# A change to a kernel

A Trainium2 kernel in Tile for eight cores. Each change is traced through the code before it is run; then its result is given, and at the end why.

## The inputs

From the reference program:

~~~python
kernel_name = 'mk_seq_preln_d1_jaxref_r4_333e51'
~~~

The reference program's inputs, by name, type and shape, before any split over the cores:

~~~text
L0_attn_u: bfloat16 [8, 1024, 256]
L0_attn_W_in: bfloat16 [2088, 256]
L0_attn_conv_w: bfloat16 [544, 1, 4]
L0_attn_conv_b: bfloat16 [544]
L0_attn_dt_bias: bfloat16 [8]
L0_attn_A_log: bfloat16 [8]
L0_attn_D_param: bfloat16 [8]
L0_attn_ln_gamma: bfloat16 [512]
L0_attn_ln_beta: bfloat16 [512]
L0_attn_W_gate: bfloat16 [512, 512]
L0_attn_b_gate: bfloat16 [512]
L0_attn_W_out: bfloat16 [256, 1024]
L0_ffn_W_fc: bfloat16 [1024, 256]
L0_ffn_ln_w: bfloat16 [1024]
L0_ffn_ln_b: bfloat16 [1024]
L0_ffn_W_proj: bfloat16 [256, 1024]
~~~

## The kernel

This version passes the check below.

~~~python
import contextlib
import concourse.bass as bass
from concourse import mybir
from concourse.kernels.custom_comms.operand import get_peer_info
from concourse.libnrt import ArmIdentity
BF = mybir.dt.bfloat16
F32 = mybir.dt.float32
ALU = mybir.AluOpType
AF = mybir.ActivationFunctionType
P = 128
T = 1024
NT = 8
D = 256
DI = 512
H = 8
N = 16
HID = 1024
PIECES = (2, 2, 1, 1, 1, 1)
def input_shard_spec():
    return {"L0_attn_u": (("core_a", "core_b", "hbm"), None, None)}
def kernel(tc, ins, outs):
    nc = tc.nc
    V, S, G, PE, SP = nc.vector, nc.scalar, nc.gpsimd, nc.tensor, nc.sync
    MM = PE.matmul
    u = ins["L0_attn_u"]
    W_in = ins["L0_attn_W_in"]
    conv_w = ins["L0_attn_conv_w"]
    conv_b = ins["L0_attn_conv_b"]
    out = outs[0]
    X = mybir.AxisListType.X
    with contextlib.ExitStack() as es:
        per = es.enter_context(tc.sbuf_pool(name="per", bufs=1))
        wk = es.enter_context(tc.sbuf_pool(name="wk", bufs=2))
        psm = es.enter_context(tc.psum_pool(name="psm", bufs=1))
        early = contextlib.ExitStack()
        pa = early.enter_context(tc.sbuf_pool(name="pa", bufs=1))
        wk3 = early.enter_context(tc.sbuf_pool(name="wk3", bufs=3))
        BANKS = {"g": 2, "x": 2, "y": 2, "s": 1, "t": 1}
        def bank(shape, dt, tag):
            return psm.tile(shape, dt, name=tag, bufs=BANKS[tag])
        def pt(name, shape, dt=BF):
            return per.tile(shape, dt, name=name)
        def pe_(name, shape, dt=BF):
            return pa.tile(shape, dt, name=name)
        def row(ap1d):
            return ap1d.unsqueeze(0).broadcast_to((P, ap1d.shape[0]))
        S.preload_act_table_set("natural_log_exp_and_others")
        U = pt("U", [P, NT, D])
        for q in range(4):
            SP.dma_start(out=U[:, q * 2:(q + 1) * 2, :], in_=u[0, q * 256:(q + 1) * 256, :].rearrange("(i p) d -> p i d", p=P))
        WbT = pe_("WbT", [P, 2, 48])
        SP.dma_start_transpose(out=WbT[:], in_=W_in[2040:2088, :])
        WxT = pe_("WxT", [P, 2, DI])
        SP.dma_start_transpose(out=WxT[:], in_=W_in[1536:2048, :])
        brow = pe_("brow", [P, 552])
        V.memset(brow[:].bitcast(F32), 0.0)
        S.dma_start(out=brow[0:1, 544:552], in_=ins["L0_attn_dt_bias"][:].unsqueeze(0))
        S.dma_start(out=brow[0:1, 0:544], in_=conv_b[:].unsqueeze(0))
        cwbc = pe_("cwbc", [P, 32, 4])
        S.dma_start(out=cwbc[:].rearrange("p c k -> p (c k)"), in_=row(conv_w[DI:DI + 32, 0, :].rearrange("c k -> (c k)")))
        alog = pt("alog", [P, H])
        S.dma_start(out=alog[:], in_=row(ins["L0_attn_A_log"][:]))
        cw = pe_("cw", [P, 4, 4])
        S.dma_start(out=cw[:], in_=conv_w[0:DI, 0, :].rearrange("(b p) k -> p b k", p=P))
        dpar = pt("dpar", [P, H])
        S.dma_start(out=dpar[:], in_=row(ins["L0_attn_D_param"][:]))
        WzT = pe_("WzT", [P, 2, 1024])
        SP.dma_start_transpose(out=WzT[:, :, DI:2 * DI], in_=W_in[DI:2 * DI, :])
        SP.dma_start_transpose(out=WzT[:, :, 0:DI], in_=W_in[0:DI, :])
        vr = pt("vr", [P, P])
        V.memset(vr[:].bitcast(F32), 0.0)
        r0 = 0
        for nm, n in (("L0_attn_ln_gamma", 4), ("L0_attn_ln_beta", 4), ("L0_attn_b_gate", 4), ("L0_ffn_ln_w", 8), ("L0_ffn_ln_b", 8)):
            SP.dma_start(out=vr[r0:r0 + n, :], in_=ins[nm][:].rearrange("(b p) -> b p", p=P))
            r0 += n
        WfT = pt("WfT", [P, 2, HID])
        SP.dma_start_transpose(out=WfT[:], in_=ins["L0_ffn_W_fc"][:, :])
        WpT = pt("WpT", [P, 8, D])
        SP.dma_start_transpose(out=WpT[:], in_=ins["L0_ffn_W_proj"][:, :])
        WgT = pt("WgT", [P, 4, DI])
        SP.dma_start_transpose(out=WgT[:], in_=ins["L0_attn_W_gate"][:, :])
        WoT = pt("WoT", [P, 8, D])
        SP.dma_start_transpose(out=WoT[:], in_=ins["L0_attn_W_out"][:, :])
        onesb = pt("onesb", [P, P])
        G.memset(onesb[:], 1.0)
        warm = bank([P, 4, P], F32, "g")
        for _ in range(20):
            MM(warm[:], onesb[:], onesb[:].unsqueeze(1).broadcast_to((P, 4, P)), start=True, stop=True)
        ident = pt("ident", [P, P])
        G.affine_select(ident[:], onesb[:], pattern=[[-1, P]], compare_op=ALU.is_equal, fill=0.0, base=0, channel_multiplier=1)
        epsb = pt("epsb", [P, 1], F32)
        G.memset(epsb[:], 1e-5)
        mhalf = pt("mhalf", [P, 4], F32)
        G.memset(mhalf[:], -0.5)
        zt = pt("zt", [P, 8])
        G.memset(zt[:].bitcast(F32), 0.0)
        onesf = pt("onesf", [P, P], F32)
        G.memset(onesf[:], 1.0)
        T80 = pe_("T80", [P, NT, 80])
        G.memset(T80[:].rearrange("p a b -> p (a b)").bitcast(F32), 0.0)
        tri = pe_("tri", [P, P], F32)
        G.affine_select(tri[:], onesf[:], pattern=[[1, P]], compare_op=ALU.is_ge, fill=0.0, base=0, channel_multiplier=-1)
        W4 = pe_("W4", [P, 2, 4, 32])
        hmask = pt("hmask", [P, H], F32)
        G.affine_select(hmask[:], onesf[:, 0:H], pattern=[[-N, H]], compare_op=ALU.is_ge, fill=0.0, base=0, channel_multiplier=1)
        G.affine_select(hmask[:], hmask[:], pattern=[[N, H]], compare_op=ALU.is_ge, fill=0.0, base=N - 1, channel_multiplier=-1)
        sel = []
        for nm, bases in (("selv", (0, 8)), ("selc", (64, 72))):
            parts = []
            for j, b0 in enumerate(bases):
                t = pt(f"{nm}{j}", [P, H], F32)
                G.affine_select(t[:], onesf[:, 0:H], pattern=[[-1, H]], compare_op=ALU.is_equal, fill=0.0, base=-b0, channel_multiplier=1)
                parts.append(t)
            G.tensor_tensor(parts[0][:], parts[0][:], parts[1][:], op=ALU.add)
            sel.append(parts[0])
        selv, selc = sel
        lsel = pt("lsel", [P, 2], F32)
        G.affine_select(lsel[:, 0:1], onesf[:, 0:1], pattern=[[0, 1]], compare_op=ALU.is_ge, fill=0.0, base=-64, channel_multiplier=1)
        G.affine_select(lsel[:, 1:2], onesf[:, 0:1], pattern=[[0, 1]], compare_op=ALU.is_ge, fill=0.0, base=15, channel_multiplier=-1)
        BC80 = pe_("BC80", [P, 2, NT, 80])
        G.memset(BC80[:].rearrange("p a b c -> p (a b c)").bitcast(F32), 0.0)
        bmask = pe_("bmask", [P, H, 64])
        G.tensor_copy(bmask[:], hmask[:].unsqueeze(2).broadcast_to((P, H, 64)))
        dI = pe_("dI", [P, H, P])
        G.tensor_tensor(dI[:], ident[:].unsqueeze(1).broadcast_to((P, H, P)), dpar[:].unsqueeze(2).broadcast_to((P, H, P)), op=ALU.mult)
        xnT = pe_("xnT", [P, 2, 3 + T])
        mv1 = pt("mv1", [P, NT, 2], F32)
        lv1 = pt("lv1", [P, NT], F32)
        rs1 = pt("rs1", [P, NT], F32)
        nm1 = pt("nm1", [P, 4], F32)
        xpT = pe_("xpT", [P, 4, 3 + T])
        mlpT = pt("mlpT", [P, 4, T])
        x0T = mlpT
        cwf = pe_("cwf", [P, 4, 4], F32)
        diag = pe_("diag", [P, 4, 4, P])
        c3 = lambda name, dt=F32: per.tile([P, NT, H], dt, name=name)
        def mkdiag(lo_, hi_):
            for j in range(lo_, hi_):
                V.tensor_scalar(diag[:, j // 4, j % 4, :], ident[:], cwf[:, j // 4, j % 4:j % 4 + 1], None, op0=ALU.mult)
        def proj(wcol, Wt, hf, tag):
            pp = bank([P, 512], F32, tag)
            for dk in range(2):
                MM(pp[:], Wt[:, dk, wcol:wcol + P], xnT[:, dk, 3 + hf * 512:3 + (hf + 1) * 512], start=(dk == 0), stop=(dk == 1))
            return pp
        def xevac(b, hf, pp):
            with tc.issue_after(lins.ins):
                S.copy(xpT[:, b, 3 + hf * 512:3 + (hf + 1) * 512], pp[:])
        man = contextlib.ExitStack()
        man.enter_context(tc.manual_schedule(engines={mybir.EngineType.DVE, mybir.EngineType.Activation}))
        V.memset(xnT[:, :, 0:3], 0.0)
        V.memset(xpT[:, :, 0:3], 0.0)
        aneg = per.tile([P, H], F32, name="aneg")
        xns = []
        def stats(i):
            st = wk.tile([P, 6], F32, name="bnst", bufs=4)
            V.bn_stats(st[:], U[:, i, :])
            return st
        def lnexp(sl_):
            S.activation(lv1[:, sl_], mv1[:, sl_, 1], AF.Ln, bias=epsb[:])
            S.activation(rs1[:, sl_], lv1[:, sl_], AF.Exp, scale=-0.5)
        def norm_act(i):
            xn = wk.tile([P, D], BF, name="xn", bufs=6)
            S.activation(xn[:], U[:, i, :], AF.Identity, scale=rs1[:, i:i + 1], bias=nm1[:, i:i + 1])
            return xn
        def norm_dve(i):
            xn = wk.tile([P, D], BF, name="xn", bufs=6)
            V.tensor_scalar(xn[:], U[:, i, :], mv1[:, i, 0:1], rs1[:, i:i + 1], op0=ALU.subtract, op1=ALU.mult)
            return xn
        sts = []
        for i in range(NT):
            sts.append(stats(i))
            if i in (1, 2, 3):
                V.bn_aggr(mv1[:, i - 1, :], sts[i - 1][:])
            if i == 3:
                V.bn_aggr(mv1[:, 3, :], sts[3][:])
                lnexp(slice(0, 4))
            if i in (5, 6):
                V.bn_aggr(mv1[:, i - 1, :], sts[i - 1][:])
            if i == 5:
                V.scalar_tensor_tensor(nm1[:], mv1[:, 0:4, 0], -1.0, rs1[:, 0:4], op0=ALU.mult, op1=ALU.mult)
                xns = [norm_act(0), norm_act(1)]
        V.bn_aggr(mv1[:, 6, :], sts[6][:])
        V.bn_aggr(mv1[:, 7, :], sts[7][:])
        lnexp(slice(4, 8))
        xns += [norm_act(2), norm_dve(3)]
        def xpose(tp, ii, xn):
            for dk in range(2):
                PE.transpose(tp[:, dk, ii * P:(ii + 1) * P], xn[:, dk * P:(dk + 1) * P], ident[:])
        tps = [bank([P, 2, 512], BF, "x") for _ in range(2)]
        for ii in range(4):
            xpose(tps[0], ii, xns[ii])
        V.tensor_copy(cwf[:], cw[:])
        for ii in range(4):
            xpose(tps[1], ii, norm_dve(4 + ii))
        S.copy(xnT[:, :, 3:515], tps[0][:])
        for dk in range(2):
            V.tensor_tensor(W4[:, dk, :, :], WbT[:, dk, 8:40].unsqueeze(1).broadcast_to((P, 4, 32)),
                            cwbc[:].rearrange("p c k -> p k c"), op=ALU.mult)
        V.tensor_copy(xnT[:, :, 515:1027], tps[1][:])
        mkdiag(0, 4)
        dtp = bank([P, NT, H], F32, "s")
        for i in range(NT):
            MM(dtp[:, i, :], onesb[:], brow[:, 544:552], start=True, stop=False)
            for dk in range(2):
                MM(dtp[:, i, :], xnT[:, dk, i * P + 3:i * P + 3 + P], WbT[:, dk, 40:48], start=False, stop=(dk == 1))
        S.activation(aneg[:], alog[:], AF.Exp)
        dtx = dtp[:]
        ab = c3("ab")
        S.activation(ab[:], dtx, AF.Abs)
        mkdiag(4, 8)
        ee = c3("ee")
        S.activation(ee[:], ab[:], AF.Exp, scale=-1.0)
        sl = c3("sl")
        S.activation(sl[:], ee[:], AF.Ln, bias=1.0)
        dt = c3("dt")
        V.scalar_tensor_tensor(dt[:], dtx, 0.0, sl[:], op0=ALU.max, op1=ALU.add)
        a = c3("a")
        V.scalar_tensor_tensor(a[:], dt[:], -1.0, aneg[:].unsqueeze(1).broadcast_to((P, NT, H)), op0=ALU.mult, op1=ALU.mult)
        dtc = c3("dtc")
        V.tensor_scalar(dtc[:], dt[:], 1e-19, None, op0=ALU.max)
        lnd = c3("lnd")
        S.activation(lnd[:], dtc[:], AF.Ln)
        mkdiag(8, 10)
        cump = bank([P, 2, NT * H], F32, "y")
        MM(cump[:, 0, :], tri[:], a[:].rearrange("p c h -> p (c h)"), start=True, stop=True)
        MM(cump[:, 1, :], onesf[:], a[:].rearrange("p c h -> p (c h)"), start=True, stop=True)
        cum = cump[:, 0, :].rearrange("p (c h) -> p c h", h=H)
        tot = cump[:, 1, :].rearrange("p (c h) -> p c h", h=H)
        wv = c3("wv")
        V.tensor_tensor(wv[:], lnd[:], cum, op=ALU.subtract)
        V.tensor_copy(T80[:, :, 0:8], cum)
        V.tensor_copy(T80[:, :, 64:72], wv[:])
        V.tensor_tensor(T80[:, :, 8:16], cum, T80[:, :, 0:8], op=ALU.subtract)
        V.tensor_tensor(T80[:, :, 72:80], wv[:], T80[:, :, 64:72], op=ALU.subtract)
        hlp = bank([80, T], BF, "t")
        for c in range(NT):
            PE.transpose(hlp[:, c * P:(c + 1) * P], T80[:, c, :], ident[:])
        we = c3("we")
        V.tensor_tensor(we[:], wv[:], tot, op=ALU.add)
        tsel = c3("tsel")
        V.tensor_tensor(tsel[:], tot, hmask[:].unsqueeze(1).broadcast_to((P, NT, H)), op=ALU.mult)
        ecum = c3("ecum", BF)
        S.activation(ecum[:], cum, AF.Exp)
        dsum = pt("dsum", [P, NT], F32)
        V.tensor_reduce(dsum[:], tsel[:], op=ALU.add, axis=X)
        HL = pe_("HL", [80, T])
        L = pe_("L", [80, T])
        for hf in range(2):
            ts = slice(hf * 512, (hf + 1) * 512)
            hins = V.tensor_copy(HL[:, ts], hlp[:, ts])
            lins = S.activation(L[:, ts], hlp[:, ts], AF.Identity, scale=lsel[0:80, 0:1], bias=lsel[0:80, 1:2])
        man.close()
        R = pe_("R", [80, H, T])
        E = pe_("E", [P, NT, H, P])
        def mkR(h, hf):
            ts = slice(hf * 512, (hf + 1) * 512)
            V.tensor_scalar(R[:, h, ts], HL[:, ts], selv[0:80, h:h + 1], selc[0:80, h:h + 1], op0=ALU.mult, op1=ALU.add)
        def epj(c, j):
            ep = bank([P, 512], F32, "yyx"[(c + j) % 3])
            MM(ep[:], L[:, c * P:(c + 1) * P], R[:, j * 4:(j + 1) * 4, c * P:(c + 1) * P], start=True, stop=True)
            S.activation(E[:, c, j * 4:(j + 1) * 4, :].rearrange("p h t -> p (h t)"), ep[:], AF.Exp)
            Ej = E[:, c, j * 4:(j + 1) * 4]
            G.affine_select(Ej, Ej, pattern=[[0, 4], [1, P]], compare_op=ALU.is_ge, fill=0.0, base=0, channel_multiplier=-1)
        def x0proj(b):
            for hf in range(2):
                pp = proj(DI + b * P, WzT, hf, "g")
                V.tensor_copy(x0T[:, b, hf * 512:(hf + 1) * 512], pp[:])
        for h in range(4):
            mkR(h, 0)
        bcp = bank([P, NT, 32], F32, "s")
        for i in range(NT):
            MM(bcp[:, i, :], onesb[:], brow[:, 512:544], start=True, stop=False)
            for k in range(4):
                for dk in range(2):
                    MM(bcp[:, i, :], xnT[:, dk, i * P + k:i * P + k + P], W4[:, dk, k, :], start=False, stop=(k == 3 and dk == 1))
        xproj = lambda b, hf: xevac(b, hf, proj(b * P, WxT, hf, "g"))
        for hf in range(2):
            xproj(0, hf)
        for c in range(4):
            epj(c, 0)
        for h in range(4, 8):
            mkR(h, 0)
        bcs = pe_("bcs", [P, NT, 32], F32)
        sg = pe_("sg", [P, NT, 32], F32)
        bins = V.tensor_copy(bcs[:], bcp[:])
        S.activation(sg[:], bcs[:], AF.Exp, scale=-1.0)
        S.activation(sg[:], sg[:], AF.Ln, bias=1.0)
        S.activation(sg[:], sg[:], AF.Exp, scale=-1.0)
        wend = c3("wend", BF)
        S.activation(wend[:], we[:], AF.Exp)
        BC = pe_("BC", [P, NT, 32])
        V.tensor_tensor(BC[:], bcs[:], sg[:], op=ALU.mult)
        for j in range(2):
            V.tensor_copy(BC80[:, j, :, 0:N], BC[:, :, j * N:(j + 1) * N])
        dec = pt("dec", [P, NT], F32)
        S.activation(dec[:], dsum[:], AF.Exp)
        for hf in range(2):
            xproj(1, hf)
        for c in range(4):
            epj(c, 1)
        for h in range(4):
            mkR(h, 1)
        with tc.issue_after(hins.ins):
            mkdiag(10, 16)
        for hf in range(2):
            xproj(2, hf)
        for c in range(4, 8):
            epj(c, 0)
        for h in range(4, 8):
            mkR(h, 1)
        for hf in range(2):
            xproj(3, hf)
        Bw = pe_("Bw", [P, NT, H, N])
        Cw = pe_("Cw", [P, NT, H, N])
        for dst, o, wgt in ((Cw, N, ecum), (Bw, 0, wend)):
            G.tensor_tensor(dst[:], BC[:, :, o:o + N].unsqueeze(2).broadcast_to((P, NT, H, N)), wgt[:].unsqueeze(3).broadcast_to((P, NT, H, N)), op=ALU.mult)
        bT = pe_("bT", [80, 2, T])
        CwT = pe_("CwT", [P, T])
        CB = pe_("CB", [P, NT, P])
        def mulM(c):
            (G if c >= 6 else V).tensor_tensor(E[:, c], E[:, c], CB[:, c, :].unsqueeze(1).broadcast_to((P, H, P)), op=ALU.mult)
        for j in range(2):
            tp = bank([80, T], BF, "t")
            for c in range(NT):
                PE.transpose(tp[:, c * P:(c + 1) * P], BC80[:, j, c, :], ident[:])
            V.tensor_copy(bT[:, j, :], tp[:])
        for c in range(4, 8):
            epj(c, 1)
        x0proj(0)
        for g in range(2):
            cbp = bank([P, 4, P], F32, "s")
            for cc in range(4):
                c = g * 4 + cc
                MM(cbp[:, cc, :], bT[:, 0, c * P:(c + 1) * P], bT[:, 1, c * P:(c + 1) * P], start=True, stop=True)
            V.tensor_copy(CB[:, g * 4:(g + 1) * 4, :], cbp[:])
        mulM(0)
        mulM(1)
        x0proj(1)
        mulM(2)
        tp = bank([P, T], BF, "t")
        for c in range(NT):
            PE.transpose(tp[:, c * P:(c + 1) * P], Cw[:, c].rearrange("p h n -> p (h n)"), ident[:])
        V.tensor_copy(CwT[:], tp[:])
        mulM(3)
        x0proj(2)
        mulM(4)
        x0proj(3)
        vp = bank([P, P], BF, "s")
        PE.transpose(vp[:], vr[:], ident[:])
        vecf = pt("vecf", [P, 28], F32)
        vins = V.tensor_copy(vecf[:], vp[:, 0:28])
        hbg = pt("hbg", [P, 4], F32)
        V.tensor_scalar(hbg[:], vecf[:, 8:12], 0.5, None, op0=ALU.mult)
        thr = pt("thr", [P, 4], F32)
        Wq = pt("Wq", [P, 8, D])
        lo = pe_("lo", [P, 1024])
        lbt = pe_("lbt", [P, 8])
        bsum = pt("bsum", [P, D], F32)
        wsm = pt("wsm", [P, D], F32)
        asum = pt("asum", [P, 4], F32)
        def absum():
            for w in range(2):
                flat = (WfT, WpT)[w][:].rearrange("p a b -> p (a b)")
                for j in range(2):
                    S.activation(lo[:], flat[:, j * 1024:(j + 1) * 1024], AF.Abs, accum_out=asum[:, 2 * w + j:2 * w + j + 1])
        def quant_thr():
            gp = bank([P, 2], F32, "t")
            av = asum[:].rearrange("p (w j) -> p w j", j=2)
            for j in range(2):
                MM(gp[:], onesf[:], av[:, :, j], start=(j == 0), stop=(j == 1))
            V.tensor_scalar(thr[:, 0:2], gp[:], 1.0 / (HID * D), 1e-6, op0=ALU.mult, op1=ALU.add)
            V.tensor_scalar(thr[:, 0:2], thr[:, 0:2], 0.5, None, op0=ALU.mult)
            V.tensor_scalar(thr[:, 2:4], thr[:, 0:2], -1.0, None, op0=ALU.mult)
        def quant_w(w):
            flat = (WfT, WpT)[w][:].rearrange("p a b -> p (a b)")
            for j in range(2):
                part = flat[:, j * 1024:(j + 1) * 1024]
                V.tensor_scalar(lo[:], part, thr[:, 2 + w:3 + w], None, op0=ALU.is_lt)
                V.tensor_scalar(part, part, thr[:, w:w + 1], None, op0=ALU.is_gt)
                V.tensor_tensor(part, part, lo[:], op=ALU.subtract)
        def quant_sums():
            V.tensor_copy(lbt[:], vecf[:, 20:28])
            for hb in range(8):
                V.tensor_scalar(Wq[:, hb, :], WpT[:, hb, :], vecf[:, 12 + hb:13 + hb], None, op0=ALU.mult)
        def quant_sums2():
            bp = bank([P, D], F32, "g")
            for hb in range(8):
                MM(bp[:], lbt[:, hb:hb + 1].broadcast_to((P, P)), WpT[:, hb, :], start=(hb == 0), stop=(hb == 7))
            S.copy(bsum[:], bp[:])
        def quant_sums3():
            wsp = bank([P, D], F32, "g")
            for hb in range(8):
                MM(wsp[:], onesb[:], Wq[:, hb, :], start=(hb == 0), stop=(hb == 7))
            S.copy(wsm[:], wsp[:])
        xs = pe_("xs", [P, NT, DI])
        ynT = pt("ynT", [P, 4, T])
        mvy = pt("mvy", [P, NT, 2], F32)
        rsy = pt("rsy", [P, NT, 3], F32)
        nmy = pt("nmy", [P, NT], F32)
        Ssts = [pe_(f"Sst{j}", [P, DI], F32) for j in range(2)]
        Sbds = [None] * NT
        sins = []
        def conv(i):
            xp = bank([P, DI], F32, "x")
            MM(xp[:], onesb[:], brow[:, 0:512], start=True, stop=False)
            for b in range(4):
                for k in range(4):
                    MM(xp[:, b * P:(b + 1) * P], xpT[:, b, i * P + k:i * P + k + P], diag[:, b, k, :], start=False, stop=(b == 3 and k == 3))
            sins.append(S.activation(xs[:, i, :], xp[:], AF.Silu))
        def state(c):
            sp = bank([P, DI], F32, "s")
            MM(sp[:], Bw[:, c].rearrange("p h n -> p (h n)"), xs[:, c, :], start=True, stop=True)
            Sst = Ssts[c % 2]
            if c == 0:
                V.tensor_copy(Sst[:], sp[:])
            else:
                V.scalar_tensor_tensor(Sst[:], Ssts[1 - c % 2][:], dec[:, c:c + 1], sp[:], op0=ALU.mult, op1=ALU.add)
            Sbds[c] = wk3.tile([P, H, 64], BF, name="Sbd", bufs=6)
            G.tensor_tensor(Sbds[c][:], Sst[:].rearrange("p (h q) -> p h q", h=H), bmask[:], op=ALU.mult)
        def zproj(b, hf):
            pz = bank([P, 512], F32, "g")
            for dk in range(2):
                MM(pz[:], WzT[:, dk, b * P:(b + 1) * P], xnT[:, dk, 3 + hf * 512:3 + (hf + 1) * 512], start=(dk == 0), stop=(dk == 1))
            zs = wk3.tile([P, 512], BF, name="zs")
            sins.append(S.activation(zs[:], pz[:], AF.Silu))
            V.tensor_tensor(mlpT[:, b, hf * 512:(hf + 1) * 512], x0T[:, b, hf * 512:(hf + 1) * 512], zs[:], op=ALU.mult)
        def yout(c):
            yp = bank([P, DI], F32, "yyyyyyxy"[c])
            if c > 0:
                MM(yp[:], CwT[:, c * P:(c + 1) * P], Sbds[c - 1][:].rearrange("p h q -> p (h q)"), start=True, stop=False)
            for h in range(H):
                sl_ = slice(h * 64, (h + 1) * 64)
                MM(yp[:, sl_], E[:, c, h, :], xs[:, c, sl_], start=(c == 0), stop=False)
                MM(yp[:, sl_], dI[:, h, :], xs[:, c, sl_], start=False, stop=(c == 0 or h == H - 1))
            st = wk.tile([P, 6], F32, name="bnst", bufs=4)
            V.bn_stats(st[:], yp[:])
            V.bn_aggr(mvy[:, c, :], st[:])
            V.tensor_scalar(rsy[:, c, 0:1], mvy[:, c, 1:2], 1e-5, None, op0=ALU.add)
            G.tensor_tensor(rsy[:, c, 1:2], rsy[:, c, 0:1], mhalf[:, 0:1], op=ALU.pow)
            V.tensor_scalar(nmy[:, c:c + 1], mvy[:, c, 0:1], -1.0, None, op0=ALU.mult)
            G.tensor_tensor(rsy[:, c, 2:3], nmy[:, c:c + 1], rsy[:, c, 1:2], op=ALU.mult)
            yn = wk.tile([P, DI], BF, name="yn")
            S.activation(yn[:], yp[:], AF.Identity, scale=rsy[:, c, 1:2], bias=rsy[:, c, 2:3])
            tp = bank([P, 4, P], BF, "t")
            for b in range(4):
                PE.transpose(tp[:, b, :], yn[:, b * P:(b + 1) * P], ident[:])
            S.copy(ynT[:, :, c * P:(c + 1) * P], tp[:])
        y2 = [pt(f"y2{hf}", [P, 4, 512]) for hf in range(2)]
        def affine(hf):
            ts = slice(hf * 512, (hf + 1) * 512)
            for b in range(4):
                V.tensor_scalar(ynT[:, b, ts], ynT[:, b, ts], vecf[:, b:b + 1], vecf[:, 4 + b:5 + b], op0=ALU.mult, op1=ALU.add)
        def gate(hf, ob):
            ts = slice(hf * 512, (hf + 1) * 512)
            gp = bank([P, 512], F32, "g")
            for kb in range(4):
                MM(gp[:], WgT[:, kb, ob * P:(ob + 1) * P], ynT[:, kb, ts], start=(kb == 0), stop=(kb == 3))
            th = wk.tile([P, 512], BF, name="th")
            S.activation(th[:], gp[:], AF.Tanh, bias=hbg[:, ob:ob + 1], scale=0.5)
            V.scalar_tensor_tensor(y2[hf][:, ob, :], th[:], 1.0, ynT[:, ob, ts], op0=ALU.add, op1=ALU.mult)
        conv(0)
        with tc.issue_after(sins[0].ins):
            absum()
        mulM(5)
        state(0)
        zproj(0, 0)
        conv(1)
        mulM(6)
        state(1)
        zproj(0, 1)
        mulM(7)
        quant_thr()
        X1 = pt("X1", [P, NT, D], F32)
        every = [pt(f"every{q}", [P, 7, n, D]) for q, n in enumerate(PIECES)]
        xn2T = pt("xn2T", [P, 2, T])
        mv2 = pt("mv2", [P, NT, 2], F32)
        rs2 = pt("rs2", [P, NT, 4], F32)
        def out_pre(g):
            op = bank([P, 2, D], F32, "sxyy"[g])
            MM(op[:], ident[:], U[:, 2 * g:2 * g + 2, :], start=True, stop=False)
            for j in range(2):
                i = 2 * g + j
                for kb in range(4):
                    MM(op[:, j, :], mlpT[:, kb, i * P:(i + 1) * P], WoT[:, kb, :], start=False, stop=False)
            return op
        def out_suf(g, op):
            gs = slice(2 * g, 2 * g + 2)
            for j in range(2):
                ii = (2 * g + j) % 4
                for kb in range(4):
                    MM(op[:, j, :], y2[g // 2][:, kb, ii * P:(ii + 1) * P], WoT[:, 4 + kb, :], start=False, stop=(j == 1 and kb == 3))
            sts = []
            for j in range(2):
                st = wk.tile([P, 6], F32, name="bnst", bufs=4)
                V.bn_stats(st[:], op[:, j, :])
                sts.append(st)
            for j in range(2):
                V.bn_aggr(mv2[:, 2 * g + j, :], sts[j][:])
            pw = V.tensor_scalar(rs2[:, gs, 0], mv2[:, gs, 1], 1e-5, None, op0=ALU.add)
            G.tensor_tensor(rs2[:, gs, 1], rs2[:, gs, 0], mhalf[:, 0:2], op=ALU.pow)
            if g >= 2:
                k = 2 * g + 1
                with tc.issue_after(pw.ins):
                    pw = V.tensor_scalar(rs2[:, k, 2:3], mv2[:, k, 0:1], -1.0, None, op0=ALU.mult)
                G.tensor_tensor(rs2[:, k, 3:4], rs2[:, k, 1:2], rs2[:, k, 2:3], op=ALU.mult)
            return pw
        def out_norm(g, op):
            xns = []
            for j in range(2):
                i = 2 * g + j
                xn = wk.tile([P, D], BF, name="xn", bufs=6)
                if g >= 2 and j == 1:
                    S.activation(xn[:], op[:, j, :], AF.Identity, scale=rs2[:, i, 1:2], bias=rs2[:, i, 3:4])
                else:
                    V.tensor_scalar(xn[:], op[:, j, :], mv2[:, i, 0:1], rs2[:, i, 1:2], op0=ALU.subtract, op1=ALU.mult)
                xns.append(xn)
            return xns
        def out_res(g, op):
            V.tensor_tensor(X1[:, 2 * g:2 * g + 2, :], op[:], bsum[:].unsqueeze(1).broadcast_to((P, 2, D)), op=ALU.add)
        def outp2(g):
            op = out_pre(g)
            pw = out_suf(g, op)
            with tc.issue_after(pw.ins):
                out_res(g, op)
            return out_norm(g, op)
        def tpose(tp, g, xns):
            for ii, xn in enumerate(xns):
                for dk in range(2):
                    PE.transpose(tp[:, dk, ii * P:(ii + 1) * P], xn[:, dk * P:(dk + 1) * P], ident[:])
            n = len(xns) * P
            S.copy(xn2T[:, :, g * 256:g * 256 + n], tp[:, :, 0:n])
        zn = [(b, hf) for b in range(1, 4) for hf in range(2)]
        for c in range(6):
            d = c + 2
            conv(d)
            if d < NT - 1:
                state(d)
            zproj(*zn[c])
            yout(c)
            if c == 3:
                quant_w(1)
            elif c == 4:
                quant_sums()
        with tc.issue_after(sins[-1].ins):
            S.preload_act_table_set("gelu_and_others")
        affine(0)
        for ob in range(4):
            gate(0, ob)
        with tc.issue_after(vins.ins):
            V.tensor_scalar(WoT[:, 4:8, :].rearrange("p a b -> p (a b)"), WoT[:, 4:8, :].rearrange("p a b -> p (a b)"), 0.5, None, op0=ALU.mult)
        yout(6)
        yout(7)
        quant_sums2()
        xa = outp2(0)
        quant_w(0)
        xa += outp2(1)
        affine(1)
        for ob in range(4):
            gate(1, ob)
        quant_sums3()
        tpose(bank([P, 2, 512], BF, "t"), 0, xa)
        early.close()
        pl = es.enter_context(tc.sbuf_pool(name="pl", bufs=1, reuse_waits="tile"))
        hTs = [pl.tile([P, 8, 512], BF, name=f"hT{hf}") for hf in range(2)]
        hT2s = [pl.tile([P, 8, 512], BF, name=f"hTq{hf}") for hf in range(2)]
        mine = [pl.tile([P, n, D], BF, name=f"mine{q}") for q, n in enumerate(PIECES)]
        fl = lambda t: t[:].rearrange("p r i d -> p r (i d)")
        m2s = [pt(f"m2{g}", [P, 5, 4], F32) for g in range(3)]
        GROUPS = ((0, 4), (4, 6), (6, 8))
        SB = "sts"
        last = []
        def fc(g, hooks={}):
            t0, t1 = GROUPS[g]
            n = (t1 - t0) * P
            hf, o = t0 // 4, (t0 % 4) * P
            per_bank = 512 // n
            hT, hT2 = hTs[hf], hT2s[hf]
            sp = bank([P, t1 - t0, 2], F32, SB[g])
            MM(sp[:].rearrange("p a b -> p (a b)"), onesb[:], zt[:, 0:2 * (t1 - t0)], start=True, stop=False)
            steps = [list(range(h, h + per_bank)) for h in range(0, 8, per_bank)]
            def stat(k):
                for hb in steps[k]:
                    for ii in range(t1 - t0):
                        for j, src in enumerate((hT, hT2)):
                            MM(sp[:, ii, j:j + 1], src[:, hb, o + ii * P:o + (ii + 1) * P], onesb[:, 0:1], start=False, stop=(hb == 7 and ii == t1 - t0 - 1 and j == 1))
            for k, hbs in enumerate(steps):
                fp = bank([P, per_bank, n], F32, "xxt"[k % 3] if g == 0 else "x")
                for jj, hb in enumerate(hbs):
                    for dk in range(2):
                        MM(fp[:, jj, :], WfT[:, dk, hb * P:(hb + 1) * P], xn2T[:, dk, t0 * P:t1 * P], start=(dk == 0), stop=(dk == 1))
                hs = slice(hbs[0], hbs[-1] + 1)
                S.activation(hT[:, hs, o:o + n], fp[:], AF.Gelu)
                (G if k == 0 and g == 0 else V).tensor_tensor(hT2[:, hs, o:o + n], hT[:, hs, o:o + n], hT[:, hs, o:o + n], op=ALU.mult)
                if k >= 2:
                    stat(k - 2)
                if k in hooks:
                    hooks[k]()
            def flush():
                stat(len(steps) - 2)
                stat(len(steps) - 1)
                return chain if g else chain()
            def chain():
                m2 = m2s[g]
                N_ = slice(0, t1 - t0)
                if True:
                    V.tensor_scalar(m2[:, 0, N_], sp[:, :, 0], -1.0 / HID, None, op0=ALU.mult)
                V.tensor_tensor(m2[:, 1, N_], m2[:, 0, N_], m2[:, 0, N_], op=ALU.mult)
                V.scalar_tensor_tensor(m2[:, 2, N_], sp[:, :, 1], 1.0 / HID, m2[:, 1, N_], op0=ALU.mult, op1=ALU.subtract)
                last[:] = [V.tensor_scalar(m2[:, 2, N_], m2[:, 2, N_], 0.0, 1e-5, op0=ALU.max, op1=ALU.add)]
                if g == 0:
                    for N2 in (slice(0, 2), slice(2, 4)):
                        G.tensor_tensor(m2[:, 3, N2], m2[:, 2, N2], mhalf[:, N2], op=ALU.pow)
                else:
                    G.tensor_tensor(m2[:, 3, N_], m2[:, 2, N_], mhalf[:, N_], op=ALU.pow)
                    G.tensor_tensor(m2[:, 4, N_], m2[:, 0, N_], m2[:, 3, N_], op=ALU.mult)
            return flush
        FT = "ggyyggyy"
        def fmain(i):
            hf, ii = divmod(i, 4)
            pp = bank([P, D], F32, FT[i])
            for hb in range(8):
                MM(pp[:], hTs[hf][:, hb, ii * P:(ii + 1) * P], Wq[:, hb, :], start=(hb == 0), stop=(hb == 7))
            return pp
        def m2of(i):
            g = 0 if i < 4 else i // 2 - 1
            return m2s[g], i - GROUPS[g][0]
        def centre(i, pp):
            m2, k = m2of(i)
            pm = pl.tile([P, D], F32, name=f"pm{i}")
            V.scalar_tensor_tensor(pm[:], wsm[:], m2[:, 0, k:k + 1], pp[:], op0=ALU.mult, op1=ALU.add)
            return pm
        def zfix(i):
            m2, k = m2of(i)
            V.scalar_tensor_tensor(X1[:, i, :], wsm[:], m2[:, 4, k:k + 1], X1[:, i, :], op0=ALU.mult, op1=ALU.add)
        def fin(i, pp):
            m2, k = m2of(i)
            q = next(q for q in range(len(PIECES)) if sum(PIECES[:q + 1]) > i)
            V.scalar_tensor_tensor(mine[q][:, i - sum(PIECES[:q]), :], pp[:], m2[:, 3, k:k + 1], X1[:, i, :], op0=ALU.mult, op1=ALU.add)
        def fproj(q):
            for i in range(sum(PIECES[:q]), sum(PIECES[:q + 1])):
                fin(i, centre(i, fmain(i)))
        by_logical = {a.logical: a for a in (ArmIdentity(k, n=128) for k in range(128))}
        def peer_of(arm):
            return get_peer_info(arm.pa, by_logical[arm.logical - arm.logical % 8].pa)
        with tc.collective(replica_groups=[list(range(8))], shared_outs=[fl(e) for e in every], sems=len(PIECES)) as cc:
            def send(q):
                for arm in tc.SwitchCoreId([mybir.EngineType.Pool], n=128):
                    r = arm.logical % 8
                    n = bin(peer_of(arm).peer_dma_mask).count("1") if r else 0
                    if r:
                        to = peer_of(arm)
                        cc.remote_dma(fl(every[q])[:, r - 1, :], mine[q][:].rearrange("p i d -> p (i d)"), remote_sem=cc.sems[q],
                                      pid=to.peer_pid, routing_id=to.peer_routing_id, dma_engine_mask=to.peer_dma_mask)
                    else:
                        if q == 0:
                            cc.wait_entry_barrier(synchronizes=[fl(every[0])])
                        got = sum(bin(peer_of(by_logical[arm.logical + k]).peer_dma_mask).count("1") for k in range(1, 8))
                        cc.wait_inc(cc.sems[q], got, acquire=[fl(every[q])])
            xb, xc = [], []
            f0 = fc(0, {3: lambda: xb.extend(outp2(2)), 5: lambda: xc.extend(outp2(3))})
            f0()
            tp = bank([P, 2, 512], BF, "t")
            tpose(tp, 2, xb)
            fproj(0)
            send(0)
            tpose(tp, 3, xc)
            fproj(1)
            send(1)
            f1 = fc(1)
            with tc.manual_schedule(engines={mybir.EngineType.DVE}):
                pm = {}
                def early4():
                    f1()()
                    pm[4] = centre(4, fmain(4))
                def send4():
                    fin(4, pm[4])
                    send(2)
                f2 = fc(2, {1: early4, 2: send4})
                chain2 = f2()
                zfix(5)
                fin(5, fmain(5))
                send(3)
                chain2()
                fin(6, centre(6, fmain(6)))
                send(4)
                zfix(7)
                fin(7, fmain(7))
                send(5)
            pid = SP.partition_id()
            with tc.If(pid == 0):
                for q, n in enumerate(PIECES):
                    for j in range(n):
                        i = sum(PIECES[:q]) + j
                        SP.dma_start(out=out[0, i * P:(i + 1) * P, :], in_=mine[q][:, j, :])
                        SP.dma_start(out=out[1:8, i * P:(i + 1) * P, :].rearrange("r p d -> p r d"), in_=every[q][:, :, j, :])
~~~

## The check

Each version is built for the chip and then run in the instruction-level simulator with its race detector on. The run must end, and the outputs must be finite and agree with the reference within bounds. A version can fail by a data race, a semaphore race, a deadlock, NaN or inf, wrong values, a read of memory that it has not written, or a refusal by the build. The simulator fills memory that was never written with NaN and refuses most reads of bytes that still belong to an earlier tile. Tile gives a tile its slot at its first write; tiles of one tag take their slots in the order in which the code first writes them, while other ready work may be reordered; a deadlock over slots is found when the kernel is built.

## Change 1, to the kernel above

~~~diff
--- before.py
+++ after.py
@@ -354,7 +354,6 @@
         thr = pt("thr", [P, 4], F32)
         Wq = pt("Wq", [P, 8, D])
         lo = pe_("lo", [P, 1024])
-        lbt = pe_("lbt", [P, 8])
         bsum = pt("bsum", [P, D], F32)
         wsm = pt("wsm", [P, D], F32)
         asum = pt("asum", [P, 4], F32)
@@ -379,19 +378,30 @@
                 V.tensor_scalar(part, part, thr[:, w:w + 1], None, op0=ALU.is_gt)
                 V.tensor_tensor(part, part, lo[:], op=ALU.subtract)
         def quant_sums():
-            V.tensor_copy(lbt[:], vecf[:, 20:28])
             for hb in range(8):
                 V.tensor_scalar(Wq[:, hb, :], WpT[:, hb, :], vecf[:, 12 + hb:13 + hb], None, op0=ALU.mult)
+        gb = T80[:, :, 0:34]
+        hl34 = HL[0:34, 0:D]
+        sel2 = pe_("sel2", [34, 2])
+        rsel = HL[0:34, D:2 * D].rearrange("p (a b) -> p a b", a=2)
+        def quant_consts():
+            G.memset(T80[:].rearrange("p a b -> p (a b)").bitcast(F32), 0.0)
+            for o in (0, 32):
+                V.tensor_copy(gb[:, :, o:o + 2], vecf[:, 12:28].rearrange("p (a b) -> p b a", a=2))
+            G.tensor_tensor(sel2[:, 0:2], ident[0:34, 0:2], ident[0:34, 32:34], op=ALU.add)
+            G.tensor_copy(rsel, sel2[:].unsqueeze(2).broadcast_to((34, 2, P)))
         def quant_sums2():
-            bp = bank([P, D], F32, "g")
+            rp_ = bank([34, D], F32, "g")
             for hb in range(8):
-                MM(bp[:], lbt[:, hb:hb + 1].broadcast_to((P, P)), WpT[:, hb, :], start=(hb == 0), stop=(hb == 7))
-            S.copy(bsum[:], bp[:])
+                MM(rp_[:], gb[:, hb, :], WpT[:, hb, :], start=(hb == 0), stop=(hb == 7))
+            V.tensor_copy(hl34, rp_[:])
+            V.tensor_tensor(hl34[32:34, :], rp_[32:34, :], hl34[32:34, :], op=ALU.subtract)
         def quant_sums3():
-            wsp = bank([P, D], F32, "g")
-            for hb in range(8):
-                MM(wsp[:], onesb[:], Wq[:, hb, :], start=(hb == 0), stop=(hb == 7))
-            S.copy(wsm[:], wsp[:])
+            sp2 = bank([P, 2, D], F32, "g")
+            for j in range(2):
+                MM(sp2[:, j, :], rsel[:, j, :], hl34, start=True, stop=True)
+            S.copy(wsm[:], sp2[:, 0, :])
+            S.copy(bsum[:], sp2[:, 1, :])
         xs = pe_("xs", [P, NT, DI])
         ynT = pt("ynT", [P, 4, T])
         mvy = pt("mvy", [P, NT, 2], F32)
@@ -540,6 +550,7 @@
             if c == 3:
                 quant_w(1)
             elif c == 4:
+                quant_consts()
                 quant_sums()
         with tc.issue_after(sins[-1].ins):
             S.preload_act_table_set("gelu_and_others")
@@ -552,12 +563,12 @@
         yout(7)
         quant_sums2()
         xa = outp2(0)
+        quant_sums3()
         quant_w(0)
         xa += outp2(1)
         affine(1)
         for ob in range(4):
             gate(1, ob)
-        quant_sums3()
         tpose(bank([P, 2, 512], BF, "t"), 0, xa)
         early.close()
         pl = es.enter_context(tc.sbuf_pool(name="pl", bufs=1, reuse_waits="tile"))
~~~

### Trace

1. The diff, hunk by hunk.
   - Hunk 1 removes `lbt`, a [128, 8] bf16 tile of pool `pa`.
   - Hunk 2 drops the `lbt` copy and names views: `gb = T80[:, :, 0:34]`, `hl34 = HL[0:34, 0:D]`, `rsel` over HL columns 256 to 511, and a new tile `sel2` [34, 2]. It adds `quant_consts`. It rewrites `quant_sums2` (bank "g", [34, 256] fp32, result into HL) and `quant_sums3` (bank "g", [128, 2, 256] fp32, result into `wsm` and `bsum`).
   - Hunk 3 calls `quant_consts()` at c == 4, before `quant_sums()`.
   - Hunk 4 moves `quant_sums3()` from after `gate(1, ·)` to between `xa = outp2(0)` and `quant_w(0)`.

2. `lbt` removed: does a reader remain? Its writer was the copy in `quant_sums`, its one reader the matmul in the old `quant_sums2`. Both lines are in the removed part, so no dangling name is left. `sel2` takes 4 bytes a partition against 16 for `lbt`, so space does not grow beyond padding.

3. Reuse of T80. Its earlier readers are the eight `PE.transpose(... T80[:, c, :], ident[:])` into `hlp` and the two subtractions that form columns 8:16 and 72:80. The new `G.memset` on the whole 8 × 80 bf16 row, as fp32, repeats an earlier legal line. T80 is the same tile, so Tile records the write-after-read edges. For o = 0 and 32, `gb[:, :, o:o + 2]` is [128, 8, 2]; the source `vecf[:, 12:28]` rearranged to `p b a` is also [128, 8, 2]. Entry (b, 0) is column 12 + b (ln_w) and entry (b, 1) is column 20 + b (ln_b). `vins` wrote `vecf[:, 0:28]` earlier. These shapes and values agree.

4. Reuse of HL. Its readers are the `mkR` calls, all earlier in the text and on the same tile; the new writes are ordered behind them by Tile's tracking. `rsel` is columns 256:512 and `hl34` columns 0:256, so they do not overlap. `pa` is closed by `early.close()`, which comes after the new place of `quant_sums3()`, so HL is still live there.

5. The selector. `sel2[p, j]` is `ident[p, j] + ident[p, 32 + j]`, thus 1 at p = j and p = 32 + j. `ident[0:34, 32:34]` and `sel2` are SBUF, as GpSimd needs. The following `G.tensor_copy(rsel, ...)` reads partitions written by the same core, and Tile supplies any wait. The broadcast gives [34, 2, 128], which matches `rsel`.

6. The sum in `quant_sums2`. For hb = 0, `start=True`; for hb = 3, neither flag; for hb = 7, `stop=True`. The stationary operand is [128, 34], the moving one [128, 256], the output [34, 256] fp32, 1 KiB in one bank. Rows 0 and 32 hold the ln_w sum, rows 1 and 33 the ln_b sum, and rows 2 to 31 are zero. WpT was made ternary by `quant_w(1)` at c == 3, before these reads. The copy into `hl34` writes all 34 rows in bf16; the next line replaces rows 32:34 with the remainder. That line has one PSUM input and one SBUF input, both starting at partition 32, which the Trainium skill's PSUM page allows (at most one tensor input from PSUM).

7. The broadcast in `quant_sums3`. Each j has K = 34, `rsel[:, j, :]` [34, 128] against `hl34` [34, 256]. Row j plus row 32 + j restores high part plus remainder. The two outputs take 1 KiB each of one 2 KiB bank, each with `start=True, stop=True`. The second clears written-bits over the bank, but by the Trainium skill's PSUM page only the bits are cleared, not the data; no later matmul adds to the first half. Hence `wsm` gets the ln_w sum and `bsum` the ln_b sum. The arithmetic closes.

8. Tag "g" order. `rp_` comes after the `gate(0, ·)` tiles, `sp2` before those of `gate(1, ·)`. Each is evacuated by lines in its own function, and neither evacuation needs a later "g" tile. Two slots suffice.

9. Who writes `bsum` before its first read? In the old text `quant_sums2` ended with `S.copy(bsum[:], bp[:])`, and `quant_sums2()` stood ahead of `xa = outp2(0)`. The new `quant_sums2` has no write of `bsum`; the sole writer is `S.copy(bsum[:], sp2[:, 1, :])` in `quant_sums3`.
   The new order of calls is `quant_sums2()`, `xa = outp2(0)`, `quant_sums3()`. `outp2(0)` runs `out_pre(0, ...)`, `out_suf(0, op)`, and then under `issue_after` calls `out_res(g, op)`, which is `V.tensor_tensor(X1[:, 2 * g:2 * g + 2, :], op[:], bsum[:]...)`. With g = 0 it reads all of `bsum` for X1 rows 0 and 1, before any instruction has written the tile.

10. Could reordering rescue step 9? Dependencies are taken from the traced order. The read has no earlier writer, so there is no read-after-write edge from the later `S.copy`; the write is instead ordered after the read. The `issue_after(pw.ins)` edge only holds `out_res` behind the `V.tensor_scalar` in `out_suf`. `bsum` is a `per` tile with its own name, so no other code fills it. Only g = 0 is hit: `outp2(1)`, and later `outp2(2)` and `outp2(3)` inside `fc(0, ...)`, follow the write.

11. Does `wsm` suffer likewise? Its readers are `centre` and `zfix`, all inside the collective block, after `quant_sums3()`. That closes.

12. Weighing. The new sums, selectors and reused tiles hold by steps 3 to 8. The one certain fault, on every schedule, is `out_res` for g = 0 reading `bsum` ahead of its only write. Since nothing has written it yet, the read meets a tile with no contents; it should be reported as an unwritten read. NaN in X1 rows 0 and 1 would only be its consequence, and a builder refusal of the slotless read is a smaller possibility. The forecast is a failure by a read of never-written memory.

Verdict before the run: it reads memory that it has not written, or goes out of bounds (chance of passing: 3 in 100).

### Result

The version read memory that it had not written, or went out of bounds.

~~~text
concourse.bass_interp.WorkerFailure: Worker process crashed during simulation: 1 (exit code 1), 2 (exit code 1), 3 (exit code 1), 4 (exit code 1), 5 (exit code 1), 6 (exit code 1), 7 (exit code 1), 8 (exit code 1)
Worker 1 raised RuntimeError: Attempt to read data for sbuf tensor bsum_676 (id: 95) accessed memory that's uninitialized
(The other workers' errors are in this exception's `raised`, and on stderr.)
~~~

## Trying a fix

Step 9 found this fault. The uninitialized `bsum_676` of Worker 1 is its `bsum`; all 8 workers crashed. The only write must precede `outp2(0)`. Moving `quant_sums3()` directly behind `quant_sums2()` supplies that, keeps `outp2` whole and keeps the new sums intact.

~~~diff
--- before.py
+++ after.py
@@ -563,6 +563,6 @@
         yout(7)
         quant_sums2()
+        quant_sums3()
         xa = outp2(0)
-        quant_sums3()
         quant_w(0)
         xa += outp2(1)
~~~

The `S.copy` into `bsum` now precedes `out_res(0, op)`, so Tile records a write-then-read edge for every g. `rp_` and `sp2` become neighbours in tag "g", whose two slots suffice, and no tile is added. The crash came before any output comparison, so an error in the selector or in the reused T80 and HL could still show; the shapes and sums close on paper, so a pass is likely. Chance of passing: 88 in 100.

The patched version passed the check.

The run confirms the new order and ends with outputs within bounds; it was not run on a chip. The patch cures the fault. It gives up the change's place for `quant_sums3()` behind `outp2(0)`. The cause's "must precede `outp2(0)`" is too strong: the write need only precede `out_res(0, op)`, so calling the parts of `outp2(0)` separately, with `out_res` after `quant_sums3()`, is another place to mend.

## Why change 1 failed

The deciding rule is that Tile takes dependencies in traced order, so a read traced ahead of a tile's only write gets no edge from it. It rests on the code's order of calls and the check's statement on unwritten memory. Before the change, `quant_sums2()` itself wrote `bsum` ahead of `outp2(0)`. On a chip `X1` rows 0 and 1 would add whatever bytes `bsum`'s place held, and `fin` carries them into the output.

The trace in hindsight. Step 9 decided it by listing the writers of `bsum` against the order of calls, and step 10 closed reordering; both hold. Step 8's "Two slots suffice" is borne out by the patched version: `outp2(0)` takes its bank from tag "s", so `rp_` and `sp2` are neighbours in tag "g" in either order of calls, and the patch did not make them "become neighbours", as the text before its run has it. The first result settles step 12's doubt between an unwritten read and a builder refusal: the build accepted the kernel and the simulator stopped at the read. The sums of steps 5 to 7 are supported by the patched version, which keeps those lines and agrees with the reference within bounds.

To carry over. When a change moves a tile's only write into another helper, list that tile's readers and check, call by call, that the helper now writing it runs before the first of them, including readers inside nested helpers such as `out_res` in `outp2`.
